# Softmax attention: query and key staging laid out with both heads of a pair stacked in the contraction rows, queries zero-padded per head

A Trainium2 kernel in raw Bass, reviewed for correctness before it was run.

## The reference

~~~python
import numpy as np
import jax
import jax.numpy as jnp
def _softmax(x, axis=-1):
    return jax.nn.softmax(x, axis=axis)
def _gelu(x):
    return jax.nn.gelu(x, approximate=True)
def _silu(x):
    return jax.nn.silu(x)
def _sigmoid(x):
    return jax.nn.sigmoid(x)
def _layernorm(x, axis=-1, eps=1e-05):
    m = jnp.mean(x, axis=axis, keepdims=True)
    v = jnp.var(x, axis=axis, keepdims=True)
    return (x - m) / jnp.sqrt(v + eps)
def _scatter_add(tgt, idx, src, axis=0):
    return tgt.at[idx].add(src)
def _segment_sum(src, seg, n):
    return jax.ops.segment_sum(src, seg, n)
kernel_name = 'mk_hybrid_d1_jaxref_r8_8b538b'
def setup_inputs(seed: int=0):
    np.random.seed(seed)
    _w = jnp.asarray
    def _L0_attn_a_setup():
        import jax, jax.numpy as jnp
        import numpy as np
        B, T, C = (8, 256, 128)
        key = jax.random.key(seed)
        ks = jax.random.split(key, 5)
        x = jax.random.normal(ks[0], (B, T, C), dtype=jnp.float32)
        Wq = jax.random.normal(ks[1], (C, C), dtype=jnp.float32) * 0.01
        Wk = jax.random.normal(ks[2], (C, C), dtype=jnp.float32) * 0.01
        Wv = jax.random.normal(ks[3], (C, C), dtype=jnp.float32) * 0.01
        Wo = jax.random.normal(ks[4], (C, C), dtype=jnp.float32) * 0.01
        bo = jnp.zeros((C,), dtype=jnp.float32)
        return {'x': x, 'Wq': Wq, 'Wk': Wk, 'Wv': Wv, 'Wo': Wo, 'bo': bo}
    _L0_attn_a_in = _L0_attn_a_setup()
    def _L0_attn_b_setup():
        import jax, jax.numpy as jnp
        import numpy as np
        D_MODEL = 128
        N_HEADS = 16
        D_K = D_MODEL // N_HEADS
        key = jax.random.key(seed)
        ks = jax.random.split(key, 11)
        s = 1.0 / np.sqrt(D_MODEL)
        x = jax.random.normal(ks[0], (2, 256, D_MODEL), dtype=jnp.float32)
        Wq = jax.random.uniform(ks[1], (D_MODEL, D_MODEL), jnp.float32, -s, s)
        bq = jax.random.uniform(ks[2], (D_MODEL,), jnp.float32, -s, s)
        Wk = jax.random.uniform(ks[3], (D_MODEL, D_MODEL), jnp.float32, -s, s)
        bk = jax.random.uniform(ks[4], (D_MODEL,), jnp.float32, -s, s)
        Wv = jax.random.uniform(ks[5], (D_MODEL, D_MODEL), jnp.float32, -s, s)
        bv = jax.random.uniform(ks[6], (D_MODEL,), jnp.float32, -s, s)
        Wo = jax.random.uniform(ks[7], (D_MODEL, D_MODEL), jnp.float32, -s, s)
        bo = jax.random.uniform(ks[8], (D_MODEL,), jnp.float32, -s, s)
        gamma = jnp.ones((D_MODEL,), jnp.float32)
        beta = jnp.zeros((D_MODEL,), jnp.float32)
        return {'x': x, 'Wq': Wq, 'bq': bq, 'Wk': Wk, 'bk': bk, 'Wv': Wv, 'bv': bv, 'Wo': Wo, 'bo': bo, 'gamma': gamma, 'beta': beta}
    _L0_attn_b_in = _L0_attn_b_setup()
    def _L0_ffn_setup():
        import jax, jax.numpy as jnp
        import numpy as np
        B, S, DIM, FFN, E = (4, 256, 128, 512, 8)
        key = jax.random.key(seed)
        k0, k1, k2, k3 = jax.random.split(key, 4)
        scale = 0.02
        return {'hidden_states': jax.random.normal(k0, (B, S, DIM), jnp.float32), 'router_w': jax.random.normal(k1, (DIM, E), jnp.float32) * scale, 'router_b': jnp.zeros((E,), jnp.float32), 'w1': jax.random.normal(k2, (E, DIM, 2 * FFN), jnp.float32) * scale, 'w2': jax.random.normal(k3, (E, FFN, DIM), jnp.float32) * scale}
    _L0_ffn_in = _L0_ffn_setup()
    _d = {'L0_attn_a_x': _L0_attn_a_in['x'], 'L0_attn_a_Wq': _L0_attn_a_in['Wq'], 'L0_attn_a_Wk': _L0_attn_a_in['Wk'], 'L0_attn_a_Wv': _L0_attn_a_in['Wv'], 'L0_attn_a_Wo': _L0_attn_a_in['Wo'], 'L0_attn_a_bo': _L0_attn_a_in['bo'], 'L0_attn_b_Wq': _L0_attn_b_in['Wq'], 'L0_attn_b_bq': _L0_attn_b_in['bq'], 'L0_attn_b_Wk': _L0_attn_b_in['Wk'], 'L0_attn_b_bk': _L0_attn_b_in['bk'], 'L0_attn_b_Wv': _L0_attn_b_in['Wv'], 'L0_attn_b_bv': _L0_attn_b_in['bv'], 'L0_attn_b_Wo': _L0_attn_b_in['Wo'], 'L0_attn_b_bo': _L0_attn_b_in['bo'], 'L0_attn_b_gamma': _L0_attn_b_in['gamma'], 'L0_attn_b_beta': _L0_attn_b_in['beta'], 'L0_ffn_router_w': _L0_ffn_in['router_w'], 'L0_ffn_router_b': _L0_ffn_in['router_b'], 'L0_ffn_w1': _L0_ffn_in['w1'], 'L0_ffn_w2': _L0_ffn_in['w2']}
    _x0 = _d['L0_attn_a_x']
    _d['L0_attn_a_x'] = jax.random.normal(jax.random.fold_in(jax.random.key(seed), 1), (2, 1024, 128), dtype=_x0.dtype)
    del _x0
    return _d
def reference(L0_attn_a_x, L0_attn_a_Wq, L0_attn_a_Wk, L0_attn_a_Wv, L0_attn_a_Wo, L0_attn_a_bo, L0_attn_b_Wq, L0_attn_b_bq, L0_attn_b_Wk, L0_attn_b_bk, L0_attn_b_Wv, L0_attn_b_bv, L0_attn_b_Wo, L0_attn_b_bo, L0_attn_b_gamma, L0_attn_b_beta, L0_ffn_router_w, L0_ffn_router_b, L0_ffn_w1, L0_ffn_w2):
    def _L0_attn_a_ref(x, Wq, Wk, Wv, Wo, bo):
        import jax, jax.numpy as jnp
        import numpy as np
        B, T, C = (8, 256, 128)
        Bn, Tn, Cn = x.shape
        q = jnp.einsum('btc,dc->btd', x, Wq) * 0.1
        k = jnp.einsum('btc,dc->btd', x, Wk) * 0.1
        v = jnp.einsum('btc,dc->btd', x, Wv)
        att = jnp.einsum('bqd,bkd->bqk', q, k)
        rows = jnp.arange(Tn)
        mask = (rows[:, None] >= rows[None, :]).astype(x.dtype)
        att = att * mask - (1.0 - mask)
        att = att / (jnp.sum(att, axis=-1, keepdims=True) + 1e-05)
        y = jnp.einsum('bqk,bkd->bqd', att, v)
        y = jnp.einsum('btc,dc->btd', y, Wo) + bo
        return y
    def _L0_attn_b_ref(x, Wq, bq, Wk, bk, Wv, bv, Wo, bo, gamma, beta):
        import jax, jax.numpy as jnp
        import numpy as np
        D_MODEL = 128
        N_HEADS = 16
        D_K = D_MODEL // N_HEADS
        B, S, D = x.shape
        q = (x @ Wq + bq).reshape(B, S, N_HEADS, D_K).transpose(0, 2, 1, 3)
        k = (x @ Wk + bk).reshape(B, S, N_HEADS, D_K).transpose(0, 2, 1, 3)
        v = (x @ Wv + bv).reshape(B, S, N_HEADS, D_K).transpose(0, 2, 1, 3)
        scale = 1.0 / jnp.sqrt(jnp.float32(D_K))
        scores = jnp.einsum('bhqd,bhkd->bhqk', q, k) * scale
        attn = jax.nn.softmax(scores, axis=-1)
        context = jnp.einsum('bhqk,bhkd->bhqd', attn, v)
        context = context.transpose(0, 2, 1, 3).reshape(B, S, D)
        output = context @ Wo + bo
        y = x + output
        mu = jnp.mean(y, axis=-1, keepdims=True)
        var = jnp.mean(jnp.square(y - mu), axis=-1, keepdims=True)
        return (y - mu) * jax.lax.rsqrt(var + 1e-05) * gamma + beta
    def _L0_ffn_ref(hidden_states, router_w, router_b, w1, w2):
        import jax, jax.numpy as jnp
        import numpy as np
        B, S, DIM, FFN, E = (4, 256, 128, 512, 8)
        b, s, d = hidden_states.shape
        x = hidden_states.reshape(-1, d)
        logits = x @ router_w + router_b
        route = jax.nn.softmax(logits, axis=1)
        max_prob = jnp.max(route, axis=1, keepdims=True)
        max_ind = jnp.argmax(route, axis=1)
        out = jnp.zeros_like(x)
        num_experts = w1.shape[0]
        for e in range(num_experts):
            h = x @ w1[e]
            a, g = jnp.split(h, 2, axis=1)
            y = jax.nn.silu(a) * g @ w2[e]
            out = jnp.where((max_ind == e)[:, None], y, out)
        out = out * max_prob
        return out.reshape(b, s, d)
    x = L0_attn_a_x
    x = x + _L0_attn_a_ref(_layernorm(x, axis=-1), L0_attn_a_Wq, L0_attn_a_Wk, L0_attn_a_Wv, L0_attn_a_Wo, L0_attn_a_bo)
    x = x + _L0_ffn_ref(_layernorm(x, axis=-1), L0_ffn_router_w, L0_ffn_router_b, L0_ffn_w1, L0_ffn_w2)
    x = x + _L0_attn_b_ref(_layernorm(x, axis=-1), L0_attn_b_Wq, L0_attn_b_bq, L0_attn_b_Wk, L0_attn_b_bk, L0_attn_b_Wv, L0_attn_b_bv, L0_attn_b_Wo, L0_attn_b_bo, L0_attn_b_gamma, L0_attn_b_beta)
    x = x + _L0_ffn_ref(_layernorm(x, axis=-1), L0_ffn_router_w, L0_ffn_router_b, L0_ffn_w1, L0_ffn_w2)
    return x
_drawn_inputs = setup_inputs
def setup_inputs(seed=0):
    import zlib
    import numpy as np
    out = dict(_drawn_inputs(seed))
    spreads = {'L0_attn_a_bo': (0.0, 0.1),
     'L0_attn_b_gamma': (1.0, 0.2),
     'L0_attn_b_beta': (0.0, 0.1),
     'L0_ffn_router_b': (0.0, 0.8)}
    factors = {'L0_attn_a_Wq': 8.0,
     'L0_attn_a_Wk': 7.315,
     'L0_attn_a_Wv': 8.0,
     'L0_attn_a_Wo': 8.0,
     'L0_attn_b_Wq': 8.0,
     'L0_attn_b_bq': 8.0,
     'L0_attn_b_Wk': 8.0,
     'L0_attn_b_bk': 8.0,
     'L0_attn_b_Wv': 3.238,
     'L0_attn_b_bv': 3.436,
     'L0_ffn_router_w': 8.0,
     'L0_ffn_w1': 8.0,
     'L0_ffn_w2': 8.0}
    for name, (base, spread) in spreads.items():
        noise = np.random.default_rng([zlib.crc32(name.encode()), seed]).standard_normal(out[name].shape)
        drawn = base * np.exp(spread * noise) if base else spread * noise
        out[name] = jnp.asarray(drawn.astype(out[name].dtype))
    for name, factor in factors.items():
        out[name] = (out[name] * factor).astype(out[name].dtype)
    return out
~~~

## The kernel before

This version passed the check below.

Parts that the change does not touch are left out, as marked.

~~~python
from contextlib import ExitStack
import concourse.bass as bass
from concourse import mybir
F32 = mybir.dt.float32
BF16 = mybir.dt.bfloat16
I32 = mybir.dt.int32
ACT = mybir.ActivationFunctionType
ALU = mybir.AluOpType
AX_X = mybir.AxisListType.X
P = 128
BATCH, SEQ = 2, 1024
NT = BATCH * SEQ // P
CH = SEQ // P
LN_EPS = 1e-5
EXPERTS, FFN = 8, 512
FJ = FFN // P
BLOCKS = NT + EXPERTS - 1
HEADS, DK = 16, 8
HG = 4
QH = 512
PARTS = 3
PRODUCTS = [(a, b) for a in range(PARTS) for b in range(PARTS - a)]
SHIFT_ROW = len(PRODUCTS) * DK
ROWS = SHIFT_ROW + PARTS
SCALE = (1.0 / DK) ** 0.5
HGROUPS = HEADS // HG
UNITS = BATCH * SEQ // QH
KT = SEQ // P
QT = QH // P
def constants():
    import numpy as np
    p = np.arange(P)
    e = np.arange(EXPERTS)
    rows = [
        np.eye(P),
        (p[:, None] < p[None, :]),
        np.tile(EXPERTS - e, (P, 1)),
        np.tile(P * np.arange(NT), (P, 1)),
        np.tile((e[None, :] <= e[:, None]).reshape(1, -1), (P, 1)),
        np.tile(np.arange(BLOCKS), (P, 1)),
    ]
    return np.ascontiguousarray(np.concatenate(rows, axis=1).astype(np.float32))
CONST_COLS = 2 * P + EXPERTS + NT + EXPERTS * EXPERTS + BLOCKS
def hybrid_layer(nc, x, a_wq, a_wk, a_wv, a_wo, a_bo, b_wq, b_bq, b_wk, b_bk, b_wv, b_bv, b_wo, b_bo,
                 b_gamma, b_beta, router_w, router_b, w1, w2, consts, out):
    with ExitStack() as ctx:
        def sb(name, shape, dt=F32):
            return ctx.enter_context(nc.sbuf_tensor(name, shape, dt))
        scope = [ctx]
        used = []
        def sem(name):
            used.append(scope[-1].enter_context(nc.semaphore(name)))
            return used[-1]
        def own(stack):
            return lambda name, shape, dt=F32: stack.enter_context(nc.sbuf_tensor(name, shape, dt))
        def dram(name, shape, dt):
            return nc.dram_tensor(name, shape, dt, kind="Internal").ap()
        psum = ctx.enter_context(nc.psum_tensor("psum", [P, 8, 512], F32))
        banks = [psum[:, n, :] for n in range(8)]
        X = sb("X", [P, NT, P])
        H = sb("H", [P, NT, P])
# ... lines 62 to 98 left out
        ys_dram = dram("ys", [BLOCKS * P, P], F32)
        qd = dram("q_parts", [len(PRODUCTS), BATCH * P, SEQ], BF16)
        kd = dram("k_parts", [len(PRODUCTS), BATCH * P, SEQ], BF16)
        def tile_of(t, i):
            return t[:, bass.ds(i, 1), :].rearrange("p a b -> p (a b)")
# ... lines 104 to 134 left out
        def linear_attention(sb):
            VX = P + 1
# ... lines 137 to 158 left out
            gT_ready, vx_ready, s_done, sT_ready, sTm_ready = (sem(f"a_{n}") for n in ("gT", "vx", "s", "sT", "sTm"))
            bd_done, o_done, o_stored, state_ready, ones_ready = (
                sem(f"a_{n}") for n in ("bd", "o", "os", "state", "ones"))
            fin, zero_ready = sem("a_fin"), sem("a_zero")
            with nc.Block() as block:
# ... lines 164 to 185 left out
                def _(pool):
                    pool.memset(zero_pad[:], 0.0).then_inc(zero_ready, 1)
                    pool.memset(neg_ones[:], -1.0)
                    pool.memset(ones_bf[:], 1.0)
                    pool.memset(vx[:], 1.0).then_inc(ones_ready, 1)
                    pool.wait_ge(x_in, 16)
                    pool.wait_ge(cast_done, 4)
# ... lines 193 to 199 left out
                def _(dve):
# ... lines 201 to 209 left out
                    norm_stats(dve, link, X, stats_done, var_ready, std_ready)
                    dve.wait_ge(ones_ready, 1)
                    with dve.Fori(0, CH) as i:
                        for b in range(BATCH):
# ... lines 214 to 267 left out
                def _(pe):
                    pe.wait_ge(const_in, 16)
                    pe.wait_ge(aw_in, 16 * 5)
                    pe.transpose(banks[0][:, 0:P], aw[:, 3, :], ident).then_inc(wT_done, 1)
                    pe.matmul(banks[1][:, 0:P], aw[:, 0, :], aw[:, 1, :], start=True, stop=True)
                    pe.wait_ge(wT_copied, 1)
                    pe.matmul(banks[1][:, P:2 * P], aw[:, 2, :], woT[:], start=True, stop=True
                              ).then_inc(wp_done, 1)
                    pe.wait_ge(wp_copied, 2)
                    pe.wait_ge(ones_ready, 1)
                    with pe.Fori(0, CH) as i:
                        for b in range(BATCH):
                            pe.wait_ge(hn_ready, i * 2 + b + 1)
                            pe.transpose(banks[4 * b][:, 0:P], hn[:, b, :], ident).then_inc(t_done, 1)
                        for b in range(BATCH):
                            n = i * 2 + b + 1
                            pe.wait_ge(hT_ready, n)
                            pe.wait_ge(state_ready, n)
                            pe.matmul(banks[4 * b + 1][:, 0:P], gmat[:], hT[:, b, :], start=True, stop=True
                                      ).then_inc(g_done, 1)
                            pe.matmul(banks[4 * b + 2][:, 0:P], hT[:, b, :], vmat[:], start=True, stop=True
                                      ).then_inc(v_done, 1)
                        for b in range(BATCH):
                            pe.wait_ge(gT_ready, i * 2 + b + 1)
                            pe.matmul(banks[4 * b][:, 0:P], hT[:, b, :], gT[:, b, :], start=True, stop=True
                                      ).then_inc(s_done, 1)
                        for b in range(BATCH):
                            pe.wait_ge(vx_ready, i * 2 + b + 1)
                            pe.matmul(banks[4 * b + 3][:, 0:VX], neg_ones[:], vx[:, b, :], start=True, stop=True)
                            pe.matmul(banks[4 * b + 3][:, VX:2 * VX], hn[:, b, :], vx[:, b, :],
                                      start=True, stop=True).then_inc(bd_done, 1)
                        for b in range(BATCH):
                            pe.matmul(banks[4 * b + 1][:, 0:VX], gT[:, b, :], state[:, b, :],
                                      start=True, stop=False)
                            pe.wait_ge(sTm_ready, i * 2 + b + 1)
                            pe.matmul(banks[4 * b + 1][:, 0:VX], sTm[:, b, :], vx[:, b, :],
                                      start=False, stop=True).then_inc(o_done, 1)
        slot_i = sb("slot_i", [P, NT], I32)
        prob = sb("prob", [P, NT])
        def experts(layer, own_sb):
# ... lines 308 to 349 left out
            with nc.Block() as block:
# ... lines 351 to 431 left out
                def _(pe):
                    pe.wait_ge(bw_in, 16 * 12)
                    def logits(g):
                        pe.wait_ge(t_copied, g + 1)
                        for k in range(4):
                            t = 4 * g + k
                            last = pe.matmul(banks[2][:, t * EXPERTS:(t + 1) * EXPERTS],
                                             hT_g[:, g % 2, k * P:(k + 1) * P], rw_sb[:], start=True, stop=True)
                        if g == NT // 4 - 1:
                            last.then_inc(l_done, 1)
# ... lines 442 to 450 left out
                    ohf = onehot_bf[:].rearrange("p t e -> p (t e)")
                    pe.matmul(banks[4][:, 0:NT * EXPERTS], ones_bf[:], ohf, start=True, stop=True)
                    pe.matmul(banks[3][:, 0:NT * EXPERTS], before_bf[:], ohf, start=True, stop=False)
                    for t in range(NT - 1):
                        last = pe.matmul(banks[3][:, (t + 1) * EXPERTS:NT * EXPERTS], ones_bf[:],
# ... lines 456 to 465 left out
                    def step(n, s, stored):
                        if inside(n):
                            e = expert_of(n)
                            pe.wait_ge(xT_ready, n + 1)
                            for half in range(2):
                                last = pe.matmul(banks[2 * s + half][:], xT[:, s, :],
                                                 w1_sb[:, bass.ds(e, 1), half * FFN:(half + 1) * FFN]
                                                 .rearrange("p a n -> p (a n)"), start=True, stop=True)
                            last.then_inc(up_done, 1)
                        if inside(n + 1):
# ... lines 476 to 500 left out
                    pool.wait_ge(h_ready, NT)
                    for t in range(NT):
                        pool.indirect_dma_start(slots_dram, bass.IndirectOffsetOnAxis(slot_i[:, t:t + 1], 0),
                                                H[:, t, :], None).then_inc(scattered, 16)
                    pool.wait_ge(y_out[0], 16 * (BLOCKS - BLOCKS // 2))
                    pool.wait_ge(y_out[1], 16 * (BLOCKS // 2))
                    for t in range(NT):
                        pool.indirect_dma_start(work[:, t, :], None, ys_dram,
                                                bass.IndirectOffsetOnAxis(slot_i[:, t:t + 1], 0)
                                                ).then_inc(gathered[t // 4], 16)
                @block.sync
                def _(sp):
                    sp.wait_ge(scattered, 16 * NT * (layer + 1))
                    for s in range(2):
                        sp.dma_start(xin[:, s, :], slots_dram[s * P:(s + 1) * P, :]).then_inc(xin_ready[s], 16)
                    def step(n, s, stored):
                        if inside(n + 2):
                            sp.wait_ge(xt_done, n + 1)
                            sp.dma_start(xin[:, s, :], slots_dram[bass.ds((n + 2) * P, P), :]
                                         ).then_inc(xin_ready[s], 16)
                        if inside(n - 2):
                            sp.wait_ge(y_ready, n - 1)
                            sp.dma_start(ys_dram[bass.ds((n - 2) * P, P), :], yout[:, s, :]).then_inc(y_out[s], 16)
                    steps(sp, step)
        def softmax_attention(stack):
            sb = own(stack)
            ctxb = sb("ctxb", [P, NT, P])
            vall = sb("vall", [P, BATCH, KT, P])
            hT_g = sb("b_hT", [P, 2, 4 * P])
            qst = sb("qst", [P, UNITS, 2, QH], BF16)
            kst = sb("kst", [P, BATCH, 2, SEQ], BF16)
            q_in = [sem(f"q_in{s}") for s in range(UNITS)]
            k_in = [sem(f"k_in{b}") for b in range(BATCH)]
            qsrc = qd.rearrange("m (g pair r d) t -> m g pair r d t", pair=2, r=2, d=DK)
            ksrc = kd.rearrange("m (g pair r d) t -> m g pair r d t", pair=2, r=2, d=DK)
            LOADS = 4
            def load_q(sp, i, s):
                b, t0 = s // 2, s % 2 * QH
                for pair in range(2):
                    for r in range(2):
                        sp.dma_start(qst[64 * r:64 * r + SHIFT_ROW, s, pair, :],
                                     qsrc[:, bass.ds(i + b * HGROUPS, 1), pair, r, :, t0:t0 + QH]
                                     .rearrange("m g d t -> m (g d) t")).then_inc(q_in[s], 16)
            def load_k(sp, i, b):
                for pair in range(2):
                    for r in range(2):
                        sp.dma_start(kst[64 * r:64 * r + SHIFT_ROW, b, pair, :],
                                     ksrc[:, bass.ds(i + b * HGROUPS, 1), pair, r, :, :]
                                     .rearrange("m g d t -> m (g d) t")).then_inc(k_in[b], 16)
            def project(sb):
                full = sb("full", [P, 2, 2, QH])
                rest = sb("rest", [P, 2, 2, QH])
                parts = sb("parts", [P, 2, 2, PARTS, QH], BF16)
                link_d, stats_done, var_ready, std_ready, h_ready = (
                    sem(f"b_{n}") for n in ("link", "stats", "var", "std", "h"))
                t_done, t_copied, qk_done, v_done, head_ready, rest_ready, mid_ready, low_ready, v_ready = (
                    sem(f"b_{n}") for n in ("t", "tc", "qk", "v", "hd", "rs", "md", "lw", "vr"))
                ones_ready = sem("b_ones")
                parts_out = [[sem(f"b_out{o}{s}") for s in range(2)] for o in range(2)]
                NG = NT // 4
                with nc.Block() as block:
                    @block.gpsimd
                    def _(pool):
                        pool.memset(kst[:], 1.0).then_inc(ones_ready, 1)
                    @block.vector
                    def _(dve):
                        link = linker(dve, link_d)
                        norm_stats(dve, link, X, stats_done, var_ready, std_ready)
                        for t in range(NT):
                            normed(dve, H[:, t, :], X[:, t, :], t).then_inc(h_ready, 1)
                        def split(n):
                            g, o = n // 2, n % 2
                            dve.wait_ge(head_ready, n + 1)
                            dve.tensor_tensor(rest[:, o, g % 2, :], full[:, o, g % 2, :],
                                              parts[:, o, g % 2, 0, :], ALU.subtract).then_inc(rest_ready, 1)
                        def low(n):
                            g, o = n // 2, n % 2
                            dve.wait_ge(mid_ready, n + 1)
                            dve.tensor_tensor(parts[:, o, g % 2, 2, :], rest[:, o, g % 2, :],
                                              parts[:, o, g % 2, 1, :], ALU.subtract).then_inc(low_ready, 1)
                        for n in range(2 * NG):
                            g = n // 2
                            split(n)
                            if n:
                                low(n - 1)
                            if n % 2:
                                dve.wait_ge(v_done, g + 1)
                                dve.tensor_tensor(vall[:, g // 2, g % 2 * 4:g % 2 * 4 + 4, :],
                                                  banks[4 + 3 * (g % 2)].rearrange("p (t c) -> p t c", t=4),
                                                  brow[:, 0:1, :].broadcast_to([P, 4, P]), ALU.add
                                                  ).then_inc(v_ready, 1)
                        low(2 * NG - 1)
                    @block.scalar
                    def _(act):
# ... lines 595 to 598 left out
                        def head(n):
                            g, o = n // 2, n % 2
                            act.wait_ge(qk_done, n + 1)
                            if g >= 2:
                                act.wait_ge(parts_out[o][g % 2], 16 * PARTS * (g // 2))
                                act.wait_ge(low_ready, n - 3)
                            src = banks[2 + o + 3 * (g % 2)]
# ... lines 606 to 622 left out
                    def _(pe):
# ... lines 624 to 629 left out
                        for g in range(NG):
                            if g + 1 < NG:
                                turn(g + 1)
                            pe.wait_ge(t_copied, g + 1)
                            base = 2 + 3 * (g % 2)
                            for o in range(2):
                                if g >= 2:
                                    pe.wait_ge(head_ready, 2 * (g - 2) + o + 1)
                                pe.matmul(banks[base + o], bw_sb[:, o, :], hT_g[:, g % 2, :], start=True, stop=True
                                          ).then_inc(qk_done, 1)
                            if g >= 2:
                                pe.wait_ge(v_ready, g - 1)
                            for k in range(4):
                                last = pe.matmul(banks[base + 2][:, k * P:(k + 1) * P],
                                                 hT_g[:, g % 2, k * P:(k + 1) * P], bw_sb[:, 2, :],
                                                 start=True, stop=True)
                            last.then_inc(v_done, 1)
                    @block.sync
                    def _(sp):
                        def store(n):
                            g, o = n // 2, n % 2
                            sp.wait_ge(low_ready, n + 1)
                            b, t0 = g // 2, g % 2 * QH
                            m = 0
                            for part in range(PARTS):
                                times = PARTS - part
                                dst = (qd, kd)[o][m:m + times, b * P:(b + 1) * P, t0:t0 + QH]
                                src = (parts[:, o, g % 2, part:part + 1, :].broadcast_to([P, times, QH]) if o == 0
                                       else parts[:, o, g % 2, 0:times, :])
                                sp.dma_start(dst.rearrange("m c t -> c m t"), src).then_inc(parts_out[o][g % 2], 16)
                                m += times
                        def stored(b):
                            for o in range(2):
                                for s in range(2):
                                    sp.wait_ge(parts_out[o][s], 16 * PARTS * (b + 1))
                        for n in range(NG):
                            store(n)
                        sp.wait_ge(ones_ready, 1)
                        stored(0)
                        load_k(sp, 0, 0)
                        load_q(sp, 0, 0)
                        load_q(sp, 0, 1)
                        for n in range(NG, 2 * NG):
                            store(n)
                        stored(1)
                        load_q(sp, 0, 2)
                        load_k(sp, 0, 1)
                        load_q(sp, 0, 3)
            def attend(sb):
                vst = sb("vst", [P, BATCH, KT, HG, 32])
                probs = sb("probs", [P, 4, HG, QH])
                shift = sb("shift", [P, 2, QT, HG])
                shift_rest = sb("shift_rest", [P, QT, HG])
                once = sb("once", [P, QT, HG])
                shift_parts = sb("shift_parts", [P, QT, HG, PARTS], BF16)
                shift_rows = sb("shift_rows", [HG * PARTS, 2, QH], BF16)
                ctxT = sb("ctxT", [P, QH])
                rden = sb("b_rden", [P, 2, QT, HG])
                shift_in = [sem(f"shift_in{s}") for s in range(UNITS)]
                v_staged = [sem(f"v_staged{b}") for b in range(BATCH)]
                act_filled, act_drained, dve_filled, dve_drained, values_done = (
                    sem(f"at_{n}") for n in ("af", "ad", "df", "dd", "values"))
                shift_link, parts_ready = sem("sh_link"), sem("sh_parts")
                ctxT_ready, rden_ready, v_clear = (sem(f"cx_{n}") for n in ("T", "rden", "vclear"))
                ACT_RING, DVE_RING, VALUE_BANK = 3, 2, banks[7]
                MAX_TILES = QT * HG
                PER_STEP = MAX_TILES // KT
                PER_UNIT = KT * HG + 1
                def schedule(first, last):
                    for s in range(UNITS):
                        for kt in range(KT):
                            ahead = s + 1 if kt < KT // 2 else s + 2
                            tile = (kt + KT // 2) % KT * PER_STEP
                            for j in range(HG):
                                yield "score", s, kt, j
                                if kt == 1 and j == 1 and (s or not first):
                                    yield "context", s - 1, 0, 0
                                if j % 2 == 0 and not (last and ahead >= UNITS):
                                    yield "max", ahead, tile + j // 2, 0
                            if kt:
# ... lines 710 to 712 left out
                            if kt == 2 and (s or not first):
                                yield "turn", s - 1, 0, 0
                            if kt == 5 and not (last and s == UNITS - 1):
                                yield "rows", s + 1, 0, 0
                opening = [("max", 0, n, 0) for n in range(MAX_TILES)]
                opening += [("rows", 0, 0, 0)] + [("max", 1, n, 0) for n in range(MAX_TILES // 2)]
                closing = [("values", UNITS - 1, KT - 1, 0), ("context", UNITS - 1, 0, 0), ("turn", UNITS - 1, 0, 0)]
                def numbered(work, to_act, to_dve):
                    out, scored = [], {}
# ... lines 722 to 734 left out
                opening, to_act, to_dve = numbered(opening, 0, 0)
                first_group, to_act, to_dve = numbered(schedule(True, False), to_act, to_dve)
                middle_group, act_end, dve_end = numbered(schedule(False, False), to_act, to_dve)
                GROUP_ACT, GROUP_DVE = act_end - to_act, dve_end - to_dve
                assert GROUP_ACT % ACT_RING == 0 and GROUP_DVE % DVE_RING == 0
                last_group, act_end, dve_end = numbered(schedule(False, True), to_act + (HGROUPS - 2) * GROUP_ACT,
                                                        to_dve + (HGROUPS - 2) * GROUP_DVE)
                closing, _, _ = numbered(closing, act_end, dve_end)
                def in_group(work, i, repeat=1):
                    for kind, s, a, j, place in work:
                        size, ring = ((GROUP_DVE, DVE_RING) if kind in ("max", "turn") else (GROUP_ACT, ACT_RING))
                        slot = place % ring
                        bank = banks[slot] if ring == ACT_RING else psum[:, ACT_RING + 2 * slot:ACT_RING + 2 * slot + 2, :]
                        place = repeat * size + (place - size) if ring == DVE_RING else place + (repeat - 1) * size
                        yield kind, i + s // UNITS, s % UNITS, i * UNITS + s, a, j, place, bank
                def rounds(eng, step):
                    for w in in_group(opening, 0):
                        step(*w)
                    for w in in_group(first_group, 0):
                        step(*w)
                    with eng.Fori(1, HGROUPS - 1) as i:
                        for w in in_group(middle_group, i, i):
                            step(*w)
                    for w in in_group(last_group, HGROUPS - 1):
                        step(*w)
                    for w in in_group(closing, HGROUPS - 1):
                        step(*w)
                def positive(n):
                    return not isinstance(n, int) or n > 0
                with nc.Block() as block:
                    @block.sync
                    def _(sp):
                        def load_shift(count, s):
                            sp.wait_ge(act_drained, count)
                            for j in range(HG):
                                row = 64 * (j % 2) + SHIFT_ROW
                                sp.dma_start(qst[row:row + PARTS, s, j // 2, :],
                                             shift_rows[j * PARTS:(j + 1) * PARTS, s % 2, :]
                                             ).then_inc(shift_in[s], 16)
                        def group(i, last):
                            for s in range(UNITS):
                                u = i * UNITS + s
                                if not (last and s == UNITS - 1):
                                    load_shift(1 + u * PER_UNIT + 6 * HG + 1, (s + 1) % UNITS)
                                if not last:
                                    sp.wait_ge(values_done, u * KT + KT)
                                    if s % 2:
                                        load_k(sp, i + 1, s // 2)
                                    load_q(sp, i + 1, s)
                        load_shift(1, 0)
                        with sp.Fori(0, HGROUPS - 1) as i:
                            group(i, False)
                        group(HGROUPS - 1, True)
                    @block.gpsimd
                    def _(pool):
                        pool.memset(once[:], 1.0).then_inc(v_clear, 1)
                        pool.memset(vst[:], 0.0).then_inc(v_clear, 1)
                        pool.wait_ge(v_clear, 2)
                        pool.memset(vst[:, :, :, :, DK:DK + 1], 1.0).then_inc(v_clear, 1)
                        def stage(i, b):
                            pool.tensor_copy(vst[:, b, :, :, 0:DK],
                                             vall[:, b, :, bass.ds(i * HG * DK, HG * DK)]
                                             .rearrange("p t (h d) -> p t h d", h=HG)).then_inc(v_staged[b], 1)
                        def make_shift(u, s, place):
                            pool.wait_ge(dve_drained, place)
                            pool.tensor_tensor(shift_parts[:, :, :, 0], shift[:, s % 2], once[:], ALU.mult
# ... lines 801 to 810 left out
                        def group(i, first, last):
                            for s in range(UNITS):
                                u = i * UNITS + s
                                if not (last and s == UNITS - 1):
                                    make_shift(u + 1, (s + 1) % UNITS, 2 * MAX_TILES + u * (MAX_TILES + 1))
                                if s == 0 and not first:
                                    pool.wait_ge(values_done, u * KT)
# ... lines 818 to 823 left out
                        make_shift(0, 0, MAX_TILES)
                        group(0, True, False)
                        with pool.Fori(1, HGROUPS - 1) as i:
                            group(i, False, False)
                        group(HGROUPS - 1, False, True)
                        pool.tensor_tensor(H[:], H[:], brow[:, 1:2, :].broadcast_to([P, NT, P]), ALU.add)
                    @block.vector
                    def _(dve):
                        def step(kind, i, s, u, a, j, place, bank):
                            if kind == "max":
                                dve.wait_ge(dve_filled, place + 1)
                                dve.tensor_reduce(shift[:, s % 2, a // HG, a % HG:a % HG + 1],
                                                  bank.rearrange("p k n -> p (k n)"), AX_X, ALU.max, negate=True
                                                  ).then_inc(dve_drained, 1)
                            elif kind == "turn":
                                dve.wait_ge(dve_filled, place + 1)
                                turned = bank[:, 0, :].rearrange("p (q h d) -> p q h d", q=QT, h=HG)
                                dve.reciprocal(rden[:, s % 2], turned[:, :, :, DK]).then_inc(rden_ready, 1)
                                dve.wait_ge(rden_ready, u + 1)
                                dve.tensor_tensor(ctxb[:, QT * s:QT * (s + 1), bass.ds(i * HG * DK, HG * DK)]
                                                  .rearrange("p q (h d) -> p q h d", h=HG),
                                                  turned[:, :, :, 0:DK],
                                                  rden[:, s % 2].unsqueeze(3).broadcast_to([P, QT, HG, DK]), ALU.mult
                                                  ).then_inc(dve_drained, 1)
                        rounds(dve, step)
                    @block.scalar
                    def _(act):
                        def step(kind, i, s, u, a, j, place, bank):
                            if kind == "score":
                                act.wait_ge(act_filled, place + 1)
                                if j == 0 and positive(u * KT + a - 3):
                                    act.wait_ge(values_done, u * KT + a - 3)
                                act.activation(probs[:, a % 4, j, :], bank, ACT.Exp, scale=SCALE
                                               ).then_inc(act_drained, 1)
                            elif kind == "rows":
                                act.wait_ge(act_filled, place + 1)
                                act.activation(shift_rows[:, s % 2, :], bank[0:HG * PARTS, :].bitcast(BF16)[:, 0:QH],
                                               ACT.Copy).then_inc(act_drained, 1)
                            elif kind == "context":
                                act.wait_ge(values_done, u * KT + KT)
                                act.activation(ctxT[:], VALUE_BANK, ACT.Copy).then_inc(ctxT_ready, 1)
                        rounds(act, step)
                    @block.tensor
                    def _(pe):
                        def step(kind, i, s, u, a, j, place, bank):
                            b = s // 2
                            if kind == "score":
                                if a == 0 and j == 0:
                                    pe.wait_ge(shift_in[s], (i + 1) * 16 * HG)
                                if positive(place - ACT_RING + 1):
                                    pe.wait_ge(act_drained, place - ACT_RING + 1)
                                base = 64 * (j % 2)
                                pe.matmul(bank, kst[base:base + ROWS, b, j // 2, a * P:(a + 1) * P],
                                          qst[base:base + ROWS, s, j // 2, :], start=True, stop=True
                                          ).then_inc(act_filled, 1)
                            elif kind == "max":
                                if a == 0:
                                    pe.wait_ge(q_in[s], (i + 1) * 16 * LOADS)
                                    pe.wait_ge(k_in[b], (i + 1) * 16 * LOADS)
                                if positive(place - DVE_RING + 1):
                                    pe.wait_ge(dve_drained, place - DVE_RING + 1)
                                qt, j = a // HG, a % HG
                                base = 64 * (j % 2)
                                for half in range(2):
                                    last = pe.matmul(bank[:, half, :],
                                                     qst[base:base + SHIFT_ROW, s, j // 2, qt * P:(qt + 1) * P],
                                                     kst[base:base + SHIFT_ROW, b, j // 2, half * 512:(half + 1) * 512],
                                                     start=True, stop=True)
                                last.then_inc(dve_filled, 1)
                            elif kind == "rows":
                                pe.wait_ge(parts_ready, u + 1)
                                if positive(place - ACT_RING + 1):
                                    pe.wait_ge(act_drained, place - ACT_RING + 1)
                                for qt in range(QT):
                                    last = pe.transpose(bank[0:HG * PARTS, :].bitcast(BF16)[:, qt * P:(qt + 1) * P],
                                                        shift_parts[:, qt, :, :].rearrange("p h n -> p (h n)"),
                                                        ident_bf[:])
                                last.then_inc(act_filled, 1)
                            elif kind == "turn":
                                pe.wait_ge(ctxT_ready, u + 1)
                                pe.wait_ge(dve_drained, place - DVE_RING + 1)
                                for qt in range(QT):
                                    last = pe.transpose(bank[:, 0, qt * P:(qt + 1) * P], ctxT[:, qt * P:(qt + 1) * P],
                                                        ident)
                                last.then_inc(dve_filled, 1)
                            elif kind == "values":
                                pe.wait_ge(act_drained, place)
                                if a == 0:
                                    pe.wait_ge(v_staged[b], i + 1)
                                    if positive(u):
                                        pe.wait_ge(ctxT_ready, u)
                                for j in range(HG):
                                    last = pe.matmul(VALUE_BANK[32 * j:32 * (j + 1), :], vst[:, b, a, j, :],
                                                     probs[:, a % 4, j, :], start=(a == 0), stop=(a == KT - 1))
                                last.then_inc(values_done, 1)
                        pe.wait_ge(v_clear, 3)
                        rounds(pe, step)
            def output():
                link_d, stats_done, var_ready, std_ready = (sem(f"o_{n}") for n in ("link", "stats", "var", "std"))
                t_done, t_copied, p_done, y_ready, n_ready = (sem(f"o_{n}") for n in ("t", "tc", "p", "y", "n"))
                NG = NT // 4
                with nc.Block() as block:
# ... lines 926 to 948 left out
                    def _(pe):
# ... lines 950 to 954 left out
                        for g in range(NG):
# ... lines 956 to 960 left out
                            for k in range(4):
                                last = pe.matmul(banks[2 + g % 2][:, k * P:(k + 1) * P],
                                                 hT_g[:, g % 2, k * P:(k + 1) * P], bw_sb[:, 3, :],
                                                 start=True, stop=True)
                            last.then_inc(p_done, 1)
            with ExitStack() as inner:
# ... lines 967 to 994 left out
_INS = ["L0_attn_a_x", "L0_attn_a_Wq", "L0_attn_a_Wk", "L0_attn_a_Wv", "L0_attn_a_Wo", "L0_attn_a_bo",
# ... lines 996 to 998 left out
def kernel(**inputs):
# ... lines 1000 to 1005 left out
    args = [nc.dram_tensor(name, a.shape, mybir.dt.from_np(a.dtype), kind="ExternalInput").ap()
            for name, a in arrays.items()]
    out = nc.dram_tensor("out", inputs["L0_attn_a_x"].shape, F32, kind="ExternalOutput").ap()
# ... lines 1009 to 1012 left out
~~~

## The change

The change stops placing the two heads of a pair at partition bases 0 and 64. The product rows of both heads now sit in one contiguous 96-row block of `kst`, with three rows of ones after it. Each head gets its own query slot in `qst`, zero outside its own 48 rows, so one matmul from partition 0 over 96 or 99 rows yields that head's scores alone. The zeros are written once by GpSimd before the first loads and persist over all head groups.

~~~diff
--- before.py
+++ after.py
@@ -19,9 +19,10 @@
 HG = 4
 QH = 512
 PARTS = 3
 PRODUCTS = [(a, b) for a in range(PARTS) for b in range(PARTS - a)]
-SHIFT_ROW = len(PRODUCTS) * DK
+PROWS = len(PRODUCTS) * DK
+SHIFT_ROW = 2 * PROWS
 ROWS = SHIFT_ROW + PARTS
 SCALE = (1.0 / DK) ** 0.5
 HGROUPS = HEADS // HG
 UNITS = BATCH * SEQ // QH
@@ -526,9 +527,9 @@
             sb = own(stack)
             ctxb = sb("ctxb", [P, NT, P])
             vall = sb("vall", [P, BATCH, KT, P])
             hT_g = sb("b_hT", [P, 2, 4 * P])
-            qst = sb("qst", [P, UNITS, 2, QH], BF16)
+            qst = sb("qst", [P, UNITS, HG, QH], BF16)
             kst = sb("kst", [P, BATCH, 2, SEQ], BF16)
             q_in = [sem(f"q_in{s}") for s in range(UNITS)]
             k_in = [sem(f"k_in{b}") for b in range(BATCH)]
             qsrc = qd.rearrange("m (g pair r d) t -> m g pair r d t", pair=2, r=2, d=DK)
@@ -537,15 +538,15 @@
             def load_q(sp, i, s):
                 b, t0 = s // 2, s % 2 * QH
                 for pair in range(2):
                     for r in range(2):
-                        sp.dma_start(qst[64 * r:64 * r + SHIFT_ROW, s, pair, :],
+                        sp.dma_start(qst[PROWS * r:PROWS * (r + 1), s, 2 * pair + r, :],
                                      qsrc[:, bass.ds(i + b * HGROUPS, 1), pair, r, :, t0:t0 + QH]
                                      .rearrange("m g d t -> m (g d) t")).then_inc(q_in[s], 16)
             def load_k(sp, i, b):
                 for pair in range(2):
                     for r in range(2):
-                        sp.dma_start(kst[64 * r:64 * r + SHIFT_ROW, b, pair, :],
+                        sp.dma_start(kst[PROWS * r:PROWS * (r + 1), b, pair, :],
                                      ksrc[:, bass.ds(i + b * HGROUPS, 1), pair, r, :, :]
                                      .rearrange("m g d t -> m (g d) t")).then_inc(k_in[b], 16)
             def project(sb):
                 full = sb("full", [P, 2, 2, QH])
@@ -560,9 +561,11 @@
                 NG = NT // 4
                 with nc.Block() as block:
                     @block.gpsimd
                     def _(pool):
-                        pool.memset(kst[:], 1.0).then_inc(ones_ready, 1)
+                        pool.memset(kst[SHIFT_ROW:P], 1.0).then_inc(ones_ready, 1)
+                        for s in range(UNITS):
+                            pool.memset(qst[:, s], 0.0).then_inc(ones_ready, 1)
                     @block.vector
                     def _(dve):
                         link = linker(dve, link_d)
                         norm_stats(dve, link, X, stats_done, var_ready, std_ready)
@@ -663,9 +666,9 @@
                                 for s in range(2):
                                     sp.wait_ge(parts_out[o][s], 16 * PARTS * (b + 1))
                         for n in range(NG):
                             store(n)
-                        sp.wait_ge(ones_ready, 1)
+                        sp.wait_ge(ones_ready, 1 + UNITS)
                         stored(0)
                         load_k(sp, 0, 0)
                         load_q(sp, 0, 0)
                         load_q(sp, 0, 1)
@@ -766,10 +769,9 @@
                     def _(sp):
                         def load_shift(count, s):
                             sp.wait_ge(act_drained, count)
                             for j in range(HG):
-                                row = 64 * (j % 2) + SHIFT_ROW
-                                sp.dma_start(qst[row:row + PARTS, s, j // 2, :],
+                                sp.dma_start(qst[SHIFT_ROW:ROWS, s, j, :],
                                              shift_rows[j * PARTS:(j + 1) * PARTS, s % 2, :]
                                              ).then_inc(shift_in[s], 16)
                         def group(i, last):
                             for s in range(UNITS):
@@ -871,24 +873,22 @@
                                 if a == 0 and j == 0:
                                     pe.wait_ge(shift_in[s], (i + 1) * 16 * HG)
                                 if positive(place - ACT_RING + 1):
                                     pe.wait_ge(act_drained, place - ACT_RING + 1)
-                                base = 64 * (j % 2)
-                                pe.matmul(bank, kst[base:base + ROWS, b, j // 2, a * P:(a + 1) * P],
-                                          qst[base:base + ROWS, s, j // 2, :], start=True, stop=True
+                                pe.matmul(bank, kst[0:ROWS, b, j // 2, a * P:(a + 1) * P],
+                                          qst[0:ROWS, s, j, :], start=True, stop=True
                                           ).then_inc(act_filled, 1)
                             elif kind == "max":
                                 if a == 0:
                                     pe.wait_ge(q_in[s], (i + 1) * 16 * LOADS)
                                     pe.wait_ge(k_in[b], (i + 1) * 16 * LOADS)
                                 if positive(place - DVE_RING + 1):
                                     pe.wait_ge(dve_drained, place - DVE_RING + 1)
                                 qt, j = a // HG, a % HG
-                                base = 64 * (j % 2)
                                 for half in range(2):
                                     last = pe.matmul(bank[:, half, :],
-                                                     qst[base:base + SHIFT_ROW, s, j // 2, qt * P:(qt + 1) * P],
-                                                     kst[base:base + SHIFT_ROW, b, j // 2, half * 512:(half + 1) * 512],
+                                                     qst[0:SHIFT_ROW, s, j, qt * P:(qt + 1) * P],
+                                                     kst[0:SHIFT_ROW, b, j // 2, half * 512:(half + 1) * 512],
                                                      start=True, stop=True)
                                 last.then_inc(dve_filled, 1)
                             elif kind == "rows":
                                 pe.wait_ge(parts_ready, u + 1)
~~~

## The check

The check is the build for the chip, then a run in the instruction-level simulator with its race detector on. The run must end, and the outputs must be finite and agree with the reference within bounds. The ways it can end:

A. it passes
B. a data race: two accesses to the same memory (SBUF, PSUM or DRAM) that nothing orders, a PSUM bank conflict among them
C. a semaphore race: a wait that different increments can meet, or an increment or clear that is not ordered with a wait and can change what the wait sees
D. deadlock or hang: instructions wait on each other for ever, whether the build finds the cycle, the simulator stops, or the run times out
E. NaN or inf turns up in an output or on the way
F. wrong values: finite, but they differ from the reference by more than the check allows
G. a read of memory that was never written or still holds another tile's data, or an access out of bounds
H. the build refuses the kernel: no space, an operand or instruction that the hardware rules do not allow, or a check of the builder such as low-precision accumulation
I. the chip stops the program with an error

## The review, before the run

**Row arithmetic.** `PRODUCTS` has 6 entries, so `PROWS` = 48, `SHIFT_ROW` = 96 and `ROWS` = 99, within 128 partitions. Head j = 2·pair + r has its keys at `kst[PROWS * r:PROWS * (r + 1), b, pair, :]`. Its queries are at `qst[PROWS * r:PROWS * (r + 1), s, 2 * pair + r, :]`. The matmuls take `kst[..., j // 2, ...]` and `qst[..., s, j, ...]`, so own rows meet own rows. The other head's 48 key rows meet zeros.

**Persistence of the zeros.** Only `load_q` and `load_shift` write `qst` after the memset. `load_q` always writes the same 48 rows of a given slot, whatever i is, and `load_shift` writes rows 96 to 98. The zero half is never overwritten in any of the four groups.

**Uninitialised reads.** `kst` is no longer memset whole; only `kst[SHIFT_ROW:P]` is. Rows 0:96 are covered by r = 0 and r = 1 for both pairs and all 1024 columns in `load_k`. The first "max" of a unit waits `k_in[b]` for `(i + 1) * 16 * LOADS`, and LOADS = 4 equals the four DMAs. `q_in[s]` counts the same way. Rows 96:99 of `kst` are the ones. Rows 96:99 of `qst` come from four DMAs against the wait `(i + 1) * 16 * HG`. No score or max operand contains an unwritten byte, and zero times a finite key stays zero.

**Memset against DMA.** GpSimd makes 1 + 4 increments of `ones_ready`, and SP waits `1 + UNITS` = 5 before any `load_k` or `load_q`. Only the full set meets that wait. PE reaches the ones and zeros through SP's wait and then `q_in`/`k_in`. The later `load_shift` DMAs come from the same SP stream, after that wait.

**Reuse across groups.** `load_q(sp, i + 1, s)` follows `values_done` at `u * KT + KT`, so every exponential and score of that unit is finished. Its max matmuls ran before its shift existed. `load_k` goes out only for odd s, when both units of the batch are done. Wider reads of 0:96 add only constant rows of `qst` and the partner head's keys, loaded under the same waits. The max reads stop at row 96 and `load_shift` writes from 96, so they stay disjoint.

**Semaphores and progress.** `numbered`, the rings, `PER_UNIT` and the drain counts are unchanged. No DMA was added or removed per group, so the deadlock picture is as before.

**Hardware rules.** Compute operands start at partition 0, and the memset of 32 partitions starts at 96. Partition 48 is only a DMA destination. Each `load_q` and `load_k` DMA keeps its shape of 48 rows by 512 or 1024. K = 99, M = 128, N = 512 fits one bank per matmul.

**Space.** `qst` grows from 8 to 16 KiB per partition. In the attend phase, `ctxb` 8, `vall` 8, `hT_g` 4, `qst` 16, `kst` 8, `vst` 8, `probs` 32 and about 5 more come to roughly 89 KiB. X, H and resident expert weights (48 KiB if fp32 and persistent), with the rest, are perhaps 80 KiB. That is about 170 KiB against the roughly 208 usable that the Trainium skill's SBUF page gives. The allocations not shown would have to be some 38 KiB larger than this to break it.

**Earlier owners of the bytes.** The `qst` memset now runs at the opening of the project block, where formerly its first write came late. Neighbouring `kst` was already memset at that point. The expert stores and gathers visible are all counted on semaphores.

**Numerics.** The same six products and three shift parts are summed, plus exact zeros, into fp32 PSUM.

The least trusted place is the SBUF budget together with the early `qst` memset, because both depend on allocations that are not shown.

A 0.91, B 0.02, C 0.01, D 0.01, E 0.005, F 0.015, G 0.01, H 0.015, I 0.005

Forecast: A

## The result

The version failed with a data race.

~~~text
RaceCondition: Serialization hazard (Pool instruction with Q7 core 0 writing SBUF partitions 96-111 then Pool instruction with Q7 core 6 writing SBUF partitions 96-111): the earlier instruction is Pool instruction #65 and engine Pool is only synchronized with Pool instructions through #64 when the current instruction issues; two Q7 cores both reading, or both writing, the same 16 SBUF partitions at the same time can corrupt data and hang the Pool engine (seen on trn2 hardware). Make the Pool engine wait for the earlier instruction's completion before it issues the current one.
Earlier instruction:
I-1573 :  PL Memset out=[dt.bfloat16@kst_set+393216:[[4096, 32], [1, 4096]]] mode=Const constant=16256  update:S[b_ones]++1
Current instruction:
I-1574 :  PL Memset out=[dt.bfloat16@qst_set:[[8192, 128], [1, 2048]]] mode=Const constant=0  update:S[b_ones]++1
~~~

## The repair

A later version passed the same check. Against the failing version:

~~~diff
--- before.py
+++ after.py
@@ -557,18 +557,19 @@
                 t_done, t_copied, qk_done, v_done, head_ready, rest_ready, mid_ready, low_ready, v_ready = (
                     sem(f"b_{n}") for n in ("t", "tc", "qk", "v", "hd", "rs", "md", "lw", "vr"))
                 ones_ready = sem("b_ones")
                 parts_out = [[sem(f"b_out{o}{s}") for s in range(2)] for o in range(2)]
                 NG = NT // 4
                 with nc.Block() as block:
                     @block.gpsimd
                     def _(pool):
                         pool.memset(kst[SHIFT_ROW:P], 1.0).then_inc(ones_ready, 1)
+                        pool.wait_ge(ones_ready, 1)
                         for s in range(UNITS):
                             pool.memset(qst[:, s], 0.0).then_inc(ones_ready, 1)
                     @block.vector
                     def _(dve):
                         link = linker(dve, link_d)
                         norm_stats(dve, link, X, stats_done, var_ready, std_ready)
                         for t in range(NT):
                             normed(dve, H[:, t, :], X[:, t, :], t).then_inc(h_ready, 1)
                         def split(n):
~~~

## Why

The fault lies between two consecutive GpSimd instructions in the `project` block:

`pool.memset(kst[SHIFT_ROW:P], 1.0).then_inc(ones_ready, 1)`
`pool.memset(qst[:, s], 0.0).then_inc(ones_ready, 1)`

They write different tensors, so no byte is shared. What they share is partitions 96-127, and the message reports the range 96-111 as written by two different Q7 cores.

The printed operands identify both instructions. The earlier one starts at element 393216 with a row of 4096 elements (2·2·1024 of `kst`). 393216 / 4096 = 96, which is `SHIFT_ROW`, and it covers 32 partitions. The constant 16256 is 0x3F80, which is 1.0 in bf16. The current one writes `qst` at offset 0, 128 rows of 8192 elements (4·4·512), 2048 of them per row (4·512). Offset 0 makes it the trip s = 0.

The message says that in the earlier memset core 0 writes partitions 96-111, and that in the current one core 6 does. This fits a split that counts 16-partition shares from the instruction's first partition. With a start of 96, core 0 gets 96-111. With a start of 0, 96-111 is the seventh share and goes to core 6.

By the same arithmetic 112-127 would go to core 1 and then core 7; the message does not report that pair. On that split core 6 has no share in the 32-partition memset, so nothing there holds it back. It may begin on `qst` while core 0 is still writing `kst`.

The only wait shown on this block's `ones_ready` (`b_ones`) in the failing version is SP's `sp.wait_ge(ones_ready, 1 + UNITS)`. It orders the memsets against the DMAs and does nothing between the two Pool instructions. The message therefore finds Pool synchronized only through #64 when #65 is the earlier instruction.

The version before had a single `pool.memset(kst[:], 1.0)` in this block, starting at partition 0. The change introduced both the start at 96 and a second Pool memset directly after it.

The repair is one line, `pool.wait_ge(ones_ready, 1)`, between the first memset and the loop. At that point only the `kst` memset can have incremented the semaphore, because the four `qst` memsets are issued after the wait. The value 1 therefore means exactly that the `kst` memset is complete. SP still waits for 1 + 4 = 5, so its count stays right.

This is a cure rather than a silencing: it adds the completion wait that the message asks for, and the run passed. The four `qst` memsets have no wait among themselves, and the repaired version passes without one. They all start at partition 0 and span 128 partitions, so on the inferred split each range stays with the same core.

The rest of the change is not itself at fault: the 96-row layout (which is why the ones start at 96), the per-head `qst` slots and the matmuls from partition 0. The repaired version keeps all of it and passes.

Another repair might be to write the ones with a memset of the whole `kst[:]`, as before, so that both memsets start at partition 0 (not run).

The evidence does not settle the exact rule by which cores are assigned. The split from the start partition is inferred from one message.

## On a chip

The tool's message says such an overlap "can corrupt data and hang the Pool engine (seen on trn2 hardware)", so harm on a chip is possible, and that rests on the message alone. The Trainium skill's GPSIMD Engine Reference supports the mechanism, since it says consecutive Pool instructions are no barrier between the Q7 cores, but its measured case is a stale read rather than two writes. Whether this pair would have gone wrong on a chip was not run.

## The review in hindsight

For ordering within the block, the review checked the memsets against SP's DMAs and PE: "GpSimd makes 1 + 4 increments of `ones_ready`, and SP waits `1 + UNITS` = 5". That is correct, but it never asked what orders the first Pool memset against the second.

It also saw the start at 96 and passed it as a legal operand, which was right: "Compute operands start at partition 0, and the memset of 32 partitions starts at 96". Nothing in it considers two instructions of one engine that write disjoint bytes of the same partitions.

The code showed the two signs of risk: `kst[SHIFT_ROW:P]` and `qst[:, s]` run back to back on GpSimd with no wait, and their start partitions differ, 96 against 0, over shared partitions. The exact core numbers could not be read from the code. The GPSIMD page assigns fixed 16-partition ranges to cores, which would suggest no conflict, so an assignment from the start partition was suggested only by the message.

The place named as least trusted, the SBUF budget and the early `qst` memset, was near the failing instruction but for other reasons. B was given 0.02.

## What to carry to other kernels

When a change makes a GpSimd instruction start at a partition other than 0, compare it with the neighbouring GpSimd instructions that touch the same partitions, even in other tensors. If the start partitions differ, the same 16 partitions may be served by different Q7 cores, and program order does not separate them. Make GpSimd itself wait on the earlier instruction's own completion increment before it issues the later one. A wait on another engine that counts both does not order them.
